# A change to a kernel

A Trainium2 kernel in Tile for eight cores. Each change is traced through the code before it is run; then its result is given, and at the end why.

## The inputs

From the reference program:

~~~python
kernel_name = 'mk_adaln_d2_jaxref_r8_0ebbdf'
~~~

The reference program's inputs, by name, type and shape, before any split over the cores:

~~~text
L0_attn_x: bfloat16 [8, 512, 128]
L0_attn_w_qkv: bfloat16 [384, 128]
L0_attn_w_out: bfloat16 [128, 128]
L0_attn_b_out: bfloat16 [128]
L0_ffn_gate_w: bfloat16 [8, 128]
L0_ffn_w1: bfloat16 [8, 128, 352]
L0_ffn_w2: bfloat16 [8, 352, 128]
L0_ffn_w3: bfloat16 [8, 128, 352]
L0_ffn_sw1: bfloat16 [128, 192]
L0_ffn_sw2: bfloat16 [192, 128]
L0_ffn_sw3: bfloat16 [128, 192]
L0_c: bfloat16 [8, 128]
L0_wmod: bfloat16 [128, 768]
L1_attn_wq_lat: bfloat16 [128, 32]
L1_attn_wk_lat: bfloat16 [128, 32]
L1_attn_wv_lat: bfloat16 [128, 32]
L1_attn_wq_heads: bfloat16 [32, 128]
L1_attn_wk_heads: bfloat16 [32, 128]
L1_attn_wv_heads: bfloat16 [32, 128]
L1_attn_w_proj: bfloat16 [128, 128]
L1_attn_b_proj: bfloat16 [128]
L1_ffn_Wr: bfloat16 [128, 8]
L1_ffn_W1: bfloat16 [8, 128, 128]
L1_ffn_W2: bfloat16 [8, 128, 128]
L1_c: bfloat16 [8, 128]
L1_wmod: bfloat16 [128, 768]
~~~

## The kernel

This version passes the check below. Parts that the changes do not touch are left out, as marked.

~~~python
import concourse.bass as bass
import concourse.tile as tile
from concourse import mybir
BF = mybir.dt.bfloat16
F32 = mybir.dt.float32
FR = mybir.dt.float32r
U32 = mybir.dt.uint32
I32 = mybir.dt.int32
AF = mybir.ActivationFunctionType
ALU = mybir.AluOpType
AX = mybir.AxisListType
ENG = mybir.EngineType
# ... lines 13 to 21 left out
def kernel(tc: tile.TileContext, ins: dict, outs: list) -> None:
    nc = tc.nc
    out = outs[0]
    V, S, P, G = nc.vector, nc.scalar, nc.tensor, nc.gpsimd
    with (
        tc.sbuf_pool(name="w", bufs=1) as wp,
        tc.sbuf_pool(name="a", bufs=2) as ap_,
        tc.psum_pool(name="ps", bufs=2) as pp,
        nc.allow_low_precision("bf16 matmul operands"),
        nc.allow_non_contiguous_dma("small parameter loads"),
    ):
        made = {}
        def W(name, shape, dt=BF):
            if name not in made:
                made[name] = wp.tile(shape, dt, name=name)
            return made[name]
        def T(name, shape, dt=BF, bufs=2):
            return ap_.tile(shape, dt, name=name, tag=name, bufs=bufs)
        def PS(name="m", shape=(128, 512), dt=F32):
            return pp.tile(list(shape), dt, name=name, tag=name, bufs={"m": 2, "s": 3}[name])
        def big():
            return PS("s", (128, 1024))
        x0 = W("x0", [128, 4, 128])
# ... lines 45 to 54 stand in the diff
        nc.sync.dma_start(out=wout[:], in_=ins["L0_attn_w_out"][:, :])
        brow = W("brow", [1, 2, 128])
        nc.sync.dma_start(out=brow[:, 0, :], in_=ins["L0_attn_b_out"].rearrange("(o d) -> o d", o=1))
        nc.sync.dma_start(out=brow[:, 1, :], in_=ins["L1_attn_b_proj"].rearrange("(o d) -> o d", o=1))
        gw = W("gw", [8, 128])
        nc.sync.dma_start(out=gw[:], in_=ins["L0_ffn_gate_w"][:, :])
        sw1 = W("sw1", [128, 256])
        sw3 = W("sw3", [128, 256])
        sw2 = W("sw2", [128, 2, 128])
        w1 = W("w1", [128, 8, 352])
        w3 = W("w3", [128, 8, 352])
        w2a = W("w2a", [128, 16, 128])
        w2b = W("w2b", [96, 8, 128])
        fw1 = W("fw1", [128, 8, 128])
        fw2 = W("fw2", [128, 8, 128])
        w2v = ins["L0_ffn_w2"]
        nc.sync.dma_start(out=sw2[:, 0, :], in_=ins["L0_ffn_sw2"][0:128, :])
        nc.sync.dma_start(out=sw2[0:64, 1, :], in_=ins["L0_ffn_sw2"][128:192, :])
        for c in range(2):
            nc.sync.dma_start(out=w2a[:, c * 8:c * 8 + 8, :],
                              in_=w2v[:, c * 128:c * 128 + 128, :].rearrange("e p d -> p e d"))
        nc.sync.dma_start(out=w2b[:], in_=w2v[:, 256:352, :].rearrange("e p d -> p e d"))
        nc.sync.dma_start(out=sw1[:, 0:192], in_=ins["L0_ffn_sw1"][:, :])
        nc.sync.dma_start(out=sw3[:, 0:192], in_=ins["L0_ffn_sw3"][:, :])
        nc.sync.dma_start(out=w1[:], in_=ins["L0_ffn_w1"].rearrange("e d h -> d e h"))
        nc.sync.dma_start(out=w3[:], in_=ins["L0_ffn_w3"].rearrange("e d h -> d e h"))
# ... lines 81 to 87 left out
        wr = W("wr", [128, 8])
        nc.sync.dma_start(out=wr[:], in_=ins["L1_ffn_Wr"][:, :])
        nc.sync.dma_start(out=fw1[:], in_=ins["L1_ffn_W1"].rearrange("e d f -> d e f"))
        nc.sync.dma_start(out=fw2[:], in_=ins["L1_ffn_W2"].rearrange("e f d -> f e d"))
        ident = W("ident", [128, 128])
# ... lines 93 to 96 left out
        G.affine_select(out=ident[:], in_=onesq[:], pattern=[[1, 128]], base=0,
                        channel_multiplier=-1, compare_op=ALU.is_equal, fill=0.0)
        pid_ = W("pid_", [128, 1], I32)
        G.iota(pid_[:], pattern=[[0, 1]], base=0, channel_multiplier=1)
        epsb = W("epsb", [128, 1], F32)
        V.memset(epsb[:], EPS)
        wpad = [W("wpad0", [128, 2, 16, 32], FR), W("wpad1", [128, 2, 16, 32])]
        wvT = [W("wvT0", [128, 128], FR), W("wvT1", [128, 128])]
        va = [W(f"va{i}", [128, 4, 16, 9]) for i in range(2)]
        V.memset(wpad[0][:].bitcast(F32), 0.0)
        V.tensor_copy(identf[:], ident[:])
        pcl = W("pcl", [128, 1], I32)
        rowq = W("rowq", [128, 1], F32)
        rows = W("rows", [128, 1], F32)
        rown = W("rown", [128, 1], F32)
        V.tensor_scalar(pcl[:], pid_[:], 24, None, op0=ALU.bitwise_and)
        V.tensor_scalar(rowq[:], pcl[:], 0.0, None, op0=ALU.is_equal)
# ... lines 114 to 127 stand in the diff
        G.affine_select(out=cmask[:], in_=onesq[:], pattern=[[1, 128]], base=0,
                        channel_multiplier=-1, compare_op=ALU.is_ge, fill=0.0)
        G.memset(wpad[1][:], 0.0)
        G.memset(va[1][:, :, :, 8:9], 1.0)
        G.memset(sw1[:, 192:256], 0.0)
        G.memset(sw3[:, 192:256], 0.0)
        G.memset(sw2[64:128, 1, :], 0.0)
        sc = W("sc", [128, 2])
        modc = W("modc", [128, 2, 6], F32)
        def modulation(L):
            ng = W("ng", [128, 2], F32)
            V.tensor_scalar(ng[:, L:L + 1], cc[:, L:L + 1], -1.0, 80.0, op0=ALU.mult, op1=ALU.min)
            S.activation(ng[:, L:L + 1], ng[:, L:L + 1], AF.Exp)
            V.tensor_scalar(ng[:, L:L + 1], ng[:, L:L + 1], 1.0, None, op0=ALU.add)
            V.reciprocal(ng[:, L:L + 1], ng[:, L:L + 1])
            V.tensor_tensor(sc[:, L:L + 1], ng[:, L:L + 1], cc[:, L:L + 1], op=ALU.mult)
            mps = PS()
            for i in range(6):
                P.matmul(mps[:, i:i + 1], wmod[L][:, i * 128:(i + 1) * 128], sc[:, L:L + 1], start=True, stop=True)
            V.tensor_copy(modc[:, L, :], mps[:, 0:6])
            for i in (1, 4):
                V.tensor_scalar(modc[:, L, i:i + 1], modc[:, L, i:i + 1], 1.0, None, op0=ALU.add)
        def layer_norm(xt, nt, scale, shift, hT, on_act):
            full = hT.dtype == FR
            dt = F32 if full else BF
            st = T("st", [128, 4, 6], F32)
            mv = T("mv", [128, 4, 2], F32)
            rs = T("rs", [128, 4], F32)
            for t in range(nt):
                V.bn_stats(st[:, t, :], xt[:, t, :])
                V.bn_aggr(mv[:, t, :], st[:, t, :])
            if on_act:
                S.activation(rs[:, 0:nt], mv[:, 0:nt, 1], AF.Ln, bias=epsb[:])
                S.activation(rs[:, 0:nt], rs[:, 0:nt], AF.Exp, scale=-0.5)
            else:
                ve = T("ve", [128, 4], F32)
                G.tensor_scalar(ve[:, 0:nt], mv[:, 0:nt, 1], EPS, None, op0=ALU.add)
                G.tensor_tensor(rs[:, 0:nt], ve[:, 0:nt], mhalf[:, 0:nt], op=ALU.pow)
            xh = T("xhf" if full else "xh", [128, 4 if full else 2, 128], dt, bufs=1 if full else 2)
            tp = PS("m", (128, 512), dt)
            for t in range(nt):
                V.tensor_scalar(xh[:, t, :], xt[:, t, :], mv[:, t, 0:1], rs[:, t:t + 1],
                                op0=ALU.subtract, op1=ALU.mult)
                P.transpose(tp[:, t * 128:(t + 1) * 128], xh[:, t, :], (identf if full else ident)[:])
            V.tensor_scalar(hT, tp[:, 0:nt * 128], scale, shift, op0=ALU.mult, op1=ALU.add)
        def pad(L, s, w):
            w = w.rearrange("p (h d) -> p h d", d=8)
            if s == 0:
                V.tensor_copy(wpad[L][:, 0, :, 0:16].rearrange("p h (c d) -> p h c d", c=2),
# ... lines 177 to 209 stand in the diff
                V.memset(z[:], 0.0)
                nk = 4 if L == 0 else t + 1
                for h in range(16):
                    g, j = divmod(h, 4)
                    r = slice(32 * j, 32 * j + 8)
                    s = PS()
                    P.matmul(s[:, 0:nk * 128], qk[0][r, g, t * 128:t * 128 + 128], qk[1][r, g, 0:nk * 128],
                             start=True, stop=True)
                    if L == 1:
                        V.tensor_tensor(s[:, t * 128:t * 128 + 128], s[:, t * 128:t * 128 + 128], nmaskq[:], op=ALU.add)
                    V.tensor_reduce(z[:, g, 32 * j + 8:32 * j + 9], s[:, 0:nk * 128], axis=AX.X, op=ALU.max)
                zt = PS()
                for g in range(4):
                    P.transpose(zt[:, g * 128:(g + 1) * 128], z[:, g, :], identf[:])
                d = qk[0][:, :, t * 128:t * 128 + 128]
                V.tensor_tensor(d, d, zt[:].rearrange("p (a b) -> p a b", a=4), op=ALU.add)
        def open_o(nt):
            o = PS()[:, 0:144 * nt]
# ... lines 228 to 236 stand in the diff
                        for a in range(2):
                            r = slice(64 * j0 + 32 * a, 64 * j0 + 32 * a + 32)
                            P.matmul(s[:, a * 512 + kk * 256:a * 512 + kk * 256 + 256],
                                     qk[1][r, g, kt * 128:(kt + 1) * 128], qk[0][r, g, q0 * 128:q0 * 128 + 256],
                                     start=True, stop=True)
                    p = T("p", [128, 1024], bufs=4)
                    S.activation(p[:], s[:], AF.Exp, scale=128 ** -0.5)
                    for a in range(2):
                        for t in range(2):
                            for kk in range(2):
                                c0 = a * 512 + kk * 256 + t * 128
                                P.matmul(o[:, t, 2 * pr + a, :], p[:, c0:c0 + 128], va[0][:, 2 * u + kk, 2 * pr + a, :],
                                         start=False, stop=u == 1 and kk == 1, skip_group_check=True)
                    yield
        def attn1(qk, q0, nt, o, safe):
            blocks, c = [], 0
            for kt in range(q0 + nt):
                f = max(kt, q0)
                blocks.append((kt, c, f))
                c += (q0 + nt - f) * 128
            for pr in range(8):
                g, j0 = divmod(pr, 2)
                s = big()
                for kt, c0, f in blocks:
                    w = (q0 + nt - f) * 128
                    for a in range(2):
                        r = slice(64 * j0 + 32 * a, 64 * j0 + 32 * a + 32)
                        P.matmul(s[:, a * 512 + c0:a * 512 + c0 + w], qk[1][r, g, kt * 128:(kt + 1) * 128],
                                 qk[0][r, g, f * 128:f * 128 + w], start=True, stop=True)
                def diag(x):
                    if nt == 2:
                        return x[:].rearrange("p (a b c) -> p a b c", a=2, b=2)[:, :, :, 0:128]
                    return x[:].rearrange("p (a b) -> p a b", a=2)[:, :, c - 128:c].unsqueeze(2)
                mshape = [128, 2, nt, 128]
                if safe:
                    for a in range(2):
                        dv = diag(s)[:, a]
                        V.tensor_tensor(dv, dv, nmask[:].unsqueeze(1).to_broadcast(mshape[:1] + mshape[2:]), op=ALU.add)
                p = T("p", [128, 1024], bufs=4)
                S.activation(p[:].rearrange("p (a b) -> p a b", a=2)[:, :, 0:c],
                             s[:].rearrange("p (a b) -> p a b", a=2)[:, :, 0:c], AF.Exp, scale=8 ** -0.5)
                if not safe:
                    dv = diag(p)
                    V.tensor_tensor(dv, dv, cmask[:].unsqueeze(1).unsqueeze(1).to_broadcast(mshape), op=ALU.mult)
                for a in range(2):
                    for t in range(nt):
                        bl = [b for b in blocks if b[2] <= q0 + t]
                        for i, (kt, c0, f) in enumerate(bl):
                            cc0 = a * 512 + c0 + (q0 + t - f) * 128
                            P.matmul(o[:, t, 2 * pr + a, :], p[:, cc0:cc0 + 128], va[1][:, kt, 2 * pr + a, :],
                                     start=False, stop=i == len(bl) - 1, skip_group_check=True)
                yield
        lst = W("lst", [128, 8, 16], F32)
        def project(L, o, t0, nt, wo, bo, xin, xout):
            n = nt * 128
            ls = lst[:, 4 * L + t0:4 * L + t0 + nt, :]
            V.tensor_scalar(ls, o[:, :, :, 8], 1e-37, None, op0=ALU.max)
            rc = T("rc", [128, 2, 16], F32)
            V.reciprocal(rc[:, 0:nt], ls)
            on = T("on", [128, 2, 128])
            V.tensor_tensor(on[:, 0:nt].rearrange("p t (h d) -> p t h d", d=8), o[:, :, :, 0:8],
                            rc[:, 0:nt].unsqueeze(3).to_broadcast([128, nt, 16, 8]), op=ALU.mult)
            tp = PS("m", (128, 512), BF)
            for t in range(nt):
                P.transpose(tp[:, t * 128:(t + 1) * 128], on[:, t, :], ident[:])
            oT = T("oT", [128, 256])
            V.tensor_copy(oT[:, 0:n], tp[:, 0:n])
            y = PS()
            P.matmul(y[:, 0:n], orow[:], bo[:, 0:n], start=True, stop=False, skip_group_check=True)
            for t in range(nt):
# ... lines 307 to 313 stand in the diff
            ls = T("ls", [128, 2, 8], F32)[:, 0:nt]
            V.tensor_copy(ls, lg[:, 0:nt * 8].rearrange("p (a b) -> p a b", b=8))
            v8 = T("v8", [128, 2, 8], F32)[:, 0:nt]
            ix = T("ix", [128, 2, 8], U32)[:, 0:nt]
            ex = T("ex", [128, 2, 8], F32)[:, 0:nt]
            ss = T("ss", [128, 2], F32)[:, 0:nt]
# ... lines 320 to 352 stand in the diff
                    S.activation(h3[0:rows], s[0:rows, 512:1024], AF.Copy)
                    G.tensor_tensor(gg[0:rows], sl[0:rows], h3[0:rows], op=ALU.mult)
# ... lines 355 to 421 stand in the diff
                    pass
        def weave(main, at):
            for k, _ in enumerate(main):
                for f in at.get(k, ()):
                    f()
        wos = [W(f"wos{i}", [128, 128]) for i in range(2)]
        bos = [W(f"bos{i}", [1, 2, 128]) for i in range(2)]
        gT = W("gT", [128, 8])
        gB = W("gB", [128, 4, 128], F32)
        def prep0():
            tps = PS("m", (128, 512), BF)
            for i in range(3):
                P.transpose(tps[:, i * 128:(i + 1) * 128], wqkv[:, i, :], ident[:])
            pad(0, 0, tps[:, 0:128])
            pad(0, 1, tps[:, 128:256])
            V.tensor_copy(wvT[0][:], tps[:, 256:384])
        def prep_gates():
            gps = PS()
            for L in range(2):
                for i, k in enumerate((2, 5)):
                    P.matmul(gps[:, (2 * L + i) * 128:(2 * L + i + 1) * 128],
                             sc[:, L:L + 1].to_broadcast([128, 128]),
                             wmod[L][:, k * 128:(k + 1) * 128], start=True, stop=True)
            gsg = W("gsg", [128, 512], F32)
            gbf = gB[:].rearrange("p a b -> p (a b)")
            V.tensor_scalar(gsg[:], gps[:], 0.0, -0.5, op0=ALU.is_ge, op1=ALU.add)
# ... lines 448 to 458 left out
            for e in range(0, 8, 4):
                G.tensor_tensor(w2b[:, e:e + 4], w2b[:, e:e + 4], gB[0:96, 1, :].unsqueeze(1).to_broadcast([96, 4, 128]),
                                op=ALU.mult)
            for t in range(2):
                G.tensor_tensor(bos[1][:, t, :], gB[0:1, 2, :], brow[:, 1, :], op=ALU.mult)
            G.tensor_tensor(wos[1][:], gB[:, 2, :], wproj[:], op=ALU.mult)
            G.tensor_tensor(fw2[:], fw2[:], gB[:, 3, :].unsqueeze(1).to_broadcast([128, 8, 128]), op=ALU.mult)
        def prep1():
            tp3 = PS("m", (128, 512), BF)
            P.transpose(tp3[:, 0:8], gw[:], ident[0:8, 0:8])
            P.transpose(tp3[0:96, 128:256], wlat[:].rearrange("p a b -> p (a b)"), ident[:])
            V.tensor_copy(gT[:], tp3[:, 0:8])
            latT = W("latT", [96, 128])
            V.tensor_copy(latT[:], tp3[0:96, 128:256])
            for i in range(3):
                p = PS()
                r = slice(32 * i, 32 * i + 32)
                P.matmul(p[:, 0:128], latT[r, :], whd[r, :], start=True, stop=True)
                if i < 2:
                    pad(1, i, p[:, 0:128])
                else:
                    V.tensor_copy(wvT[1][:], p[:, 0:128])
        xa = W("xa", [128, 4, 128], F32)
        xb = W("xb", [128, 4, 128], F32)
        xc = W("xc", [128, 4, 128], F32)
        yo1 = W("yo1", [128, 384])
        yo2 = W("yo2", [128, 130])
        qk0 = [W(f"qk0{s}", [128, 4, 512], FR) for s in range(2)]
# ... lines 487 to 556 stand in the diff
        def check(sl, col):
            lv, ov = lst[:, sl, :], okt[:].rearrange("p (a b) -> p a b", b=16)[:, sl, :]
            V.tensor_scalar(ov, lv, LMIN, None, op0=ALU.is_gt)
            V.scalar_tensor_tensor(ov, lv, LMAX, ov, op0=ALU.is_lt, op1=ALU.mult)
            V.tensor_reduce(yo2[:, 128 + col:129 + col], okt[:, sl.start * 16:sl.stop * 16], axis=AX.X, op=ALU.add)
        def store(ev, t0, nt):
            if nt == 1:
                nc.sync.dma_start(out=out[:, t0 * 128:(t0 + 1) * 128, :].rearrange("r p d -> p r d"), in_=ev[:, :, 0:128])
            else:
                for t in range(nt):
                    nc.sync.dma_start(out=out[:, (t0 + t) * 128:(t0 + t + 1) * 128, :].rearrange("r p d -> p r d"),
                                      in_=ev[:, :, t * 128:(t + 1) * 128])
        groups = [list(range(8))]
        def gather(ev, yo):
            with tc.collective(replica_groups=groups, shared_outs=[ev[:]], sems=1) as col:
                (recv,) = col.sems
                inc = col.remote_dma_broadcast_einops(ev[:], yo[:], remote_sem=recv, repeat="R p f -> S p R f")
                col.wait_inc(recv, 16, acquire=[ev[:]])
        def early():
            gather(ev1, yo1)
            store(ev1, 0, 3)
            check(slice(0, 7), 0)
        with tc.manual_schedule(engines={ENG.Activation}):
            modulation(0)
# ... lines 581 to 611 left out
~~~

## The check

Each version is built for the chip and then run in the instruction-level simulator with its race detector on. The run must end, and the outputs must be finite and agree with the reference within bounds. A version can fail by a data race, a semaphore race, a deadlock, NaN or inf, wrong values, a read of memory that it has not written, or a refusal by the build. The simulator fills memory that was never written with NaN and refuses most reads of bytes that still belong to an earlier tile. Tile gives a tile its slot at its first write; tiles of one tag take their slots in the order in which the code first writes them, while other ready work may be reordered; a deadlock over slots is found when the kernel is built.

## Change 1, to the kernel above

~~~diff
--- before.py
+++ after.py
@@ -45,10 +45,13 @@
         wqkv = W("wqkv", [128, 3, 128])
         cc = W("cc", [128, 2])
         wmod = [W(f"wmod{i}", [128, 768]) for i in range(2)]
+        xin = ins["L0_attn_x"][0].rearrange("(t p) d -> p t d", p=128)
+        S.preload_act_table_set("natural_log_exp_and_others")
+        nc.sync.dma_start(out=x0[:, 0:2], in_=xin[:, 0:2])
         nc.sync.dma_start(out=cc[:, 0:1], in_=ins["L0_c"].rearrange("o d -> d o"))
-        S.dma_start(out=x0[:], in_=ins["L0_attn_x"][0].rearrange("(t p) d -> p t d", p=128))
+        nc.sync.dma_start(out=wqkv[:], in_=ins["L0_attn_w_qkv"].rearrange("(t p) d -> p t d", p=128))
         nc.sync.dma_start(out=wmod[0][:], in_=ins["L0_wmod"][:, :])
-        S.dma_start(out=wqkv[:], in_=ins["L0_attn_w_qkv"].rearrange("(t p) d -> p t d", p=128))
+        nc.sync.dma_start(out=x0[:, 2:4], in_=xin[:, 2:4])
         nc.sync.dma_start(out=cc[:, 1:2], in_=ins["L1_c"].rearrange("o d -> d o"))
         nc.sync.dma_start(out=wmod[1][:], in_=ins["L1_wmod"][:, :])
         wout = W("wout", [128, 128])
@@ -114,14 +117,14 @@
         V.tensor_scalar(rows[:], pcl[:], 8.0, None, op0=ALU.is_equal)
         V.tensor_scalar(rown[:], rows[:], -1.0, None, op0=ALU.mult)
         orow = W("orow", [1, 128])
-        zrow = W("zrow", [1, 288])
+        zrow = W("zrow", [1, 512])
         V.memset(orow[:], 1.0)
         V.memset(zrow[:], 0.0)
         V.memset(va[0][:, :, :, 8:9], 1.0)
         mhalf = W("mhalf", [128, 8], F32)
         G.memset(mhalf[:], -0.5)
-        ebase = W("ebase", [128, 16], F32)
-        G.memset(ebase[:], 2.718281828459045)
+        half = W("half", [128, 16], F32)
+        G.memset(half[:], 0.5)
         iot = W("iot", [128, 8], F32)
         G.iota(iot[:], pattern=[[1, 8]], base=0, channel_multiplier=0,
                allow_small_or_imprecise_dtypes=True)
@@ -177,33 +180,37 @@
                               w.unsqueeze(2).to_broadcast([128, 16, 2, 8]))
             else:
                 V.tensor_copy(wpad[L][:, 1, :, 0:8], w)
-        def qkv(L, hT, t0, nt, qk, safe, act=()):
+        def values(L, hT, t0, nt):
             n = nt * 128
+            vps = PS()
+            for t in range(nt):
+                P.matmul(vps[:, t * 128:(t + 1) * 128], hT[:, t * 128:(t + 1) * 128], wvT[L][:], start=True, stop=True)
+            V.tensor_copy(va[L][:, t0:t0 + nt, :, 0:8], vps[:, 0:n].rearrange("p (t h d) -> p t h d", t=nt, d=8))
+        def wgrp(L, s, g):
+            return wpad[L][:, s, 4 * g:4 * g + 4, :].rearrange("p a b -> p (a b)")
+        def qk_tokens(L, hT, t0, qk, g0, ng, shift, k_act=False):
             lo = t0 * 128
-            for g in range(4):
-                p = big()
-                for s in (1, 0):
-                    P.matmul(p[:, s * 512:s * 512 + n], wpad[L][:, s, 4 * g:4 * g + 4, :].rearrange("p a b -> p (a b)"),
-                             hT, start=True, stop=True)
-                pq, pk = p[:, 0:n], p[:, 512:512 + n]
-                if g in act:
-                    S.activation(qk[1][:, g, lo:lo + n], pk, AF.Identity, bias=rown[:])
-                else:
-                    V.tensor_scalar(qk[1][:, g, lo:lo + n], pk, rown[:], None, op0=ALU.add)
-                if safe:
-                    V.tensor_scalar(qk[0][:, g, lo:lo + n], pq, rowq[:], None, op0=ALU.mult)
-                else:
-                    f = T("f", [128, 512], F32)
-                    V.tensor_scalar(f[:, 0:n], pq, rows[:], rowq[:], op0=ALU.mult, op1=ALU.add)
-                    V.tensor_tensor(qk[0][:, g, lo:lo + n], f[:, 0:n], pq, op=ALU.mult)
-                if g == 0:
-                    vps = PS()
-                    for t in range(nt):
-                        P.matmul(vps[:, t * 128:(t + 1) * 128], hT[:, t * 128:(t + 1) * 128], wvT[L][:],
-                                 start=True, stop=True)
-                    V.tensor_copy(va[L][:, t0:t0 + nt, :, 0:8],
-                                  vps[:, 0:n].rearrange("p (t h d) -> p t h d", t=nt, d=8))
-                yield
+            p = big()
+            for s in (1, 0):
+                for i in range(ng):
+                    P.matmul(p[:, s * 512 + i * 256:s * 512 + i * 256 + 256], wgrp(L, s, g0 + i), hT, start=True, stop=True)
+            pq, pk = (p[:, s * 512:s * 512 + 256 * ng] for s in range(2))
+            dq, dk = (qk[s][:, g0:g0 + ng, lo:lo + 256] for s in range(2))
+            r = lambda a: a.rearrange("p (a b) -> p a b", a=ng)
+            if shift == "none":
+                (S.copy if k_act else V.tensor_copy)(dk, r(pk))
+                V.tensor_copy(dq, r(pq))
+                return
+            if k_act:
+                S.activation(dk, r(pk), AF.Identity, bias=rown[:])
+            else:
+                V.tensor_scalar(dk, r(pk), rown[:], None, op0=ALU.add)
+            if shift == "max":
+                V.tensor_scalar(dq, r(pq), rowq[:], None, op0=ALU.mult)
+            else:
+                f = T("f", [128, 512], F32)[:, 0:256 * ng]
+                V.tensor_scalar(f, pq, rows[:], rowq[:], op0=ALU.mult, op1=ALU.add)
+                V.tensor_tensor(dq, r(f), r(pq), op=ALU.mult)
         def true_max(L, qk, tiles):
             for t in tiles:
                 z = T("z", [128, 4, 128], F32, bufs=1)
@@ -228,9 +235,9 @@
             P.matmul(o, orow[:], zrow[:, 0:144 * nt], start=True, stop=False, skip_group_check=True)
             return o.rearrange("p (t h d) -> p t h d", t=nt, d=9)
         def attn0(qk, q0, o, safe):
-            for pr in range(8):
-                g, j0 = divmod(pr, 2)
-                for u in range(2):
+            for u in range(2):
+                for pr in range(8):
+                    g, j0 = divmod(pr, 2)
                     s = big()
                     for kk in range(2):
                         kt = 2 * u + kk
@@ -307,7 +314,7 @@
                 P.matmul(y[:, t * 128:(t + 1) * 128], oT[:, t * 128:(t + 1) * 128], wo,
                          start=False, stop=t == nt - 1, skip_group_check=True)
             V.tensor_tensor(xout, y[:, 0:n].rearrange("p (t d) -> p t d", d=128), xin, op=ALU.add)
-        def route(hT, nt, gT, on_act):
+        def route(hT, nt, gT, exp_on):
             lg = PS()
             for t in range(nt):
                 P.matmul(lg[:, t * 8:(t + 1) * 8], hT[:, t * 128:(t + 1) * 128], gT, start=True, stop=True)
@@ -320,33 +327,51 @@
             for t in range(nt):
                 V.max(v8[:, t, :], ls[:, t, :])
             V.tensor_tensor(ex, ls, v8[:, :, 0:1].to_broadcast([128, nt, 8]), op=ALU.subtract)
-            if on_act:
-                S.activation(ex, ex, AF.Exp)
-            else:
-                G.tensor_tensor(ex, ebase[:, 0:nt * 8].rearrange("p (a b) -> p a b", b=8), ex, op=ALU.pow)
             for t in range(nt):
                 V.max_index(ix[:, t, :], v8[:, t, :], ls[:, t, :])
             fx = T("fx", [128, 2, 2], F32)[:, 0:nt]
             V.tensor_copy(fx, ix[:, :, 0:2])
             eq = T("eq", [128, 2, 2, 8], F32)[:, :, 0:nt]
-            for k in range(2):
-                V.tensor_tensor(eq[:, k], iot[:].unsqueeze(1).to_broadcast([128, nt, 8]),
-                                fx[:, :, k:k + 1].to_broadcast([128, nt, 8]), op=ALU.is_equal)
+            V.tensor_tensor(eq, iot[:].unsqueeze(1).unsqueeze(1).to_broadcast([128, 2, nt, 8]),
+                            fx.rearrange("p t k -> p k t").unsqueeze(3).to_broadcast([128, 2, nt, 8]), op=ALU.is_equal)
             V.tensor_tensor(eq[:, 0], eq[:, 0], eq[:, 1], op=ALU.add)
-            V.tensor_reduce(ss, ex, axis=AX.X, op=ALU.add)
-            V.reciprocal(ss, ss)
-            V.tensor_tensor(eq[:, 0], eq[:, 0], ex, op=ALU.mult)
-            cb = T("cb", [128, 2, 8], F32, bufs=3)[:, 0:nt]
-            V.tensor_tensor(cb, eq[:, 0], ss.unsqueeze(2).to_broadcast([128, nt, 8]), op=ALU.mult)
-            return cb
-        def ffn0(hT, cb, xin, xout):
+            def finish(out):
+                if exp_on == "exp":
+                    S.activation(ex, ex, AF.Exp)
+                else:
+                    S.activation(ex, ex, AF.Tanh, scale=0.5)
+                    den = T("den", [128, 2, 8], F32)[:, 0:nt]
+                    V.tensor_scalar(den, ex, -1.0, 1.0, op0=ALU.mult, op1=ALU.add)
+                    V.reciprocal(den, den)
+                    V.scalar_tensor_tensor(ex, ex, 1.0, den, op0=ALU.add, op1=ALU.mult)
+                V.tensor_reduce(ss, ex, axis=AX.X, op=ALU.add)
+                V.tensor_tensor(eq[:, 0], eq[:, 0], ex, op=ALU.mult)
+                V.reciprocal(ss, ss)
+                V.tensor_tensor(out, eq[:, 0], ss.unsqueeze(2).to_broadcast([128, nt, 8]), op=ALU.mult)
+            return finish
+        def scaled(hT, cb, nt, xs):
+            n = nt * 128
+            ne = 512 // n
+            for e in range(0, 8, ne):
+                p = PS()
+                for k in range(ne):
+                    for t in range(nt):
+                        P.matmul(p[:, k * n + t * 128:k * n + t * 128 + 128],
+                                 cb[:, t, e + k:e + k + 1].to_broadcast([128, 128]), ident[:], start=True, stop=True)
+                V.tensor_tensor(xs[:, e:e + ne, :], hT.unsqueeze(1).to_broadcast([128, ne, n]),
+                                p[:].rearrange("p (a b) -> p a b", a=ne), op=ALU.mult)
+        def open_y(n):
+            y = PS()[:, 0:n]
+            P.matmul(y, orow[:], zrow[:, 0:n], start=True, stop=False, skip_group_check=True)
+            return y
+        def ffn0(hT, xs, xin, xout, splits):
             def job(rows, chunks, split):
                 s = big()
-                for i, (a, b) in enumerate(chunks):
+                for i, (a, b, xe) in enumerate(chunks):
                     P.matmul(s[0:rows, i * 256:(i + 1) * 256], a, hT, start=True, stop=True)
-                    P.matmul(s[0:rows, 512 + i * 256:512 + (i + 1) * 256], b, hT, start=True, stop=True)
+                    P.matmul(s[0:rows, 512 + i * 256:512 + (i + 1) * 256], b, xe, start=True, stop=True)
                 sl = T("sl", [128, 512], bufs=3)
-                gg = T("gg", [128, 512], bufs=6)
+                gg = T("gg", [128, 512], bufs=4)
                 S.activation(sl[0:rows], s[0:rows, 0:512], AF.Silu)
                 if split:
                     h3 = T("h3c", [128, 512], bufs=3)
@@ -355,67 +380,65 @@
                 else:
                     V.tensor_tensor(gg[0:rows], sl[0:rows], s[0:rows, 512:1024], op=ALU.mult)
                 return gg
-            y = PS()
-            gg = job(128, [(sw1[:, c * 128:c * 128 + 128], sw3[:, c * 128:c * 128 + 128]) for c in range(2)], False)
-            for t in range(2):
-                for c in range(2):
-                    P.matmul(y[:, t * 128:t * 128 + 128], gg[:, c * 256 + t * 128:c * 256 + t * 128 + 128], sw2[:, c, :],
-                             start=c == 0, stop=c == 1)
-            V.tensor_tensor(xout, y[:, 0:256].rearrange("p (t d) -> p t d", d=128), xin, op=ALU.add)
-            yield
+            y = open_y(256)
+            jobs = [(128, [(sw1[:, c * 128:c * 128 + 128], sw3[:, c * 128:c * 128 + 128], hT, sw2[:, c, :]) for c in range(2)])]
             for e in range(0, 8, 2):
-                g3 = job(96, [(w1[:, e + k, 256:352], w3[:, e + k, 256:352]) for k in range(2)], True)
+                for k in range(2):
+                    jobs.append((128, [(w1[:, e + k, c * 128:(c + 1) * 128], w3[:, e + k, c * 128:(c + 1) * 128],
+                                        xs[:, e + k, :], w2a[:, 8 * c + e + k, :]) for c in range(2)]))
+                jobs.append((96, [(w1[:, e + k, 256:352], w3[:, e + k, 256:352], xs[:, e + k, :], w2b[:, e + k, :])
+                                  for k in range(2)]))
+            for ji, (rows, chunks) in enumerate(jobs):
+                gg = job(rows, [c[:3] for c in chunks], ji in splits)
+                for i, c in enumerate(chunks):
+                    for t in range(2):
+                        P.matmul(y[:, t * 128:t * 128 + 128], gg[0:rows, i * 256 + t * 128:i * 256 + t * 128 + 128], c[3],
+                                 start=False, stop=ji == len(jobs) - 1 and i == 1, skip_group_check=True)
                 yield
-                g12 = []
-                for k in range(2):
-                    g12.append(job(128, [(w1[:, e + k, c * 128:(c + 1) * 128], w3[:, e + k, c * 128:(c + 1) * 128])
-                                         for c in range(2)], False))
-                    yield
-                y = PS()
-                for k in range(2):
-                    for t in range(2):
-                        yy = y[:, (2 * k + t) * 128:(2 * k + t + 1) * 128]
-                        for c in range(2):
-                            P.matmul(yy, g12[k][:, c * 256 + t * 128:c * 256 + t * 128 + 128], w2a[:, 8 * c + e + k, :],
-                                     start=c == 0, stop=False)
-                        P.matmul(yy, g3[0:96, k * 256 + t * 128:k * 256 + t * 128 + 128], w2b[:, e + k, :],
-                                 start=False, stop=True)
-                for k in range(2):
-                    for t in range(2):
-                        V.scalar_tensor_tensor(xout[:, t, :], y[:, (2 * k + t) * 128:(2 * k + t + 1) * 128],
-                                               cb[:, t, e + k:e + k + 1], xout[:, t, :], op0=ALU.mult, op1=ALU.add)
-        def ffn1(hT, cb, nt, xin, xout, fast):
+            V.tensor_tensor(xout, y.rearrange("p (t d) -> p t d", d=128), xin, op=ALU.add)
+        def ffn1(xs, nt, xin, xout):
             n = nt * 128
-            acc = xin
             ne = 1024 // n
+            y = open_y(n)
             for e in range(0, 8, ne):
                 s = big()
                 q = T("q", [128, 1024])
                 r = T("r", [128, 1024])
                 for k in range(ne):
-                    P.matmul(s[:, k * n:(k + 1) * n], fw1[:, e + k, :], hT, start=True, stop=True)
-                for b in range(2):
-                    sl = slice(512 * b, 512 * b + 512)
-                    if fast:
-                        S.activation(r[:, sl], s[:, sl], AF.Relu)
-                        V.tensor_tensor(q[:, sl], r[:, sl], r[:, sl], op=ALU.mult)
-                    else:
-                        V.tensor_scalar(r[:, sl], s[:, sl], 0.0, None, op0=ALU.max)
-                        G.tensor_tensor(q[:, sl], r[:, sl], r[:, sl], op=ALU.mult)
-                    y = PS()
-                    me = ne // 2
-                    for k in range(me):
-                        for t in range(nt):
-                            c0 = k * n + t * 128
-                            P.matmul(y[:, c0:c0 + 128], q[:, 512 * b + c0:512 * b + c0 + 128],
-                                     fw2[:, e + me * b + k, :], start=True, stop=True)
-                    for k in range(me):
-                        ex = e + me * b + k
-                        for t in range(nt):
-                            c0 = k * n + t * 128
-                            V.scalar_tensor_tensor(xout[:, t, :] if ex == 7 else acc[:, t, :], y[:, c0:c0 + 128],
-                                                   cb[:, t, ex:ex + 1], acc[:, t, :], op0=ALU.mult, op1=ALU.add)
-                    yield
+                    P.matmul(s[:, k * n:(k + 1) * n], fw1[:, e + k, :], xs[:, e + k, :], start=True, stop=True)
+                S.activation(r[:], s[:], AF.Relu)
+                G.tensor_tensor(q[:], r[:], r[:], op=ALU.mult)
+                for k in range(ne):
+                    for t in range(nt):
+                        P.matmul(y[:, t * 128:t * 128 + 128], q[:, k * n + t * 128:k * n + t * 128 + 128],
+                                 fw2[:, e + k, :], start=False, stop=e + k == 7, skip_group_check=True)
+                yield
+            V.tensor_tensor(xout, y.rearrange("p (t d) -> p t d", d=128), xin, op=ALU.add)
+        def ffn1_last(hT, xin, xout):
+            s = big()
+            q = T("q", [128, 1024])
+            r = T("r", [128, 1024])
+            for k in range(8):
+                P.matmul(s[:, k * 128:(k + 1) * 128], fw1[:, k, :], hT, start=True, stop=True)
+            for b in range(2):
+                sl = slice(512 * b, 512 * b + 512)
+                S.activation(r[:, sl], s[:, sl], AF.Relu)
+                G.tensor_tensor(q[:, sl], r[:, sl], r[:, sl], op=ALU.mult) if b == 0 else \
+                    S.activation(q[:, sl], r[:, sl], AF.Square)
+            y = big()
+            for k in range(8):
+                P.matmul(y[:, k * 128:(k + 1) * 128], q[:, k * 128:(k + 1) * 128], fw2[:, k, :], start=True, stop=True)
+            cb = yield
+            ac = T("ac", [128, 2, 128], F32)
+            for k in range(8):
+                a = ac[:, k % 2, :]
+                if k == 1:
+                    V.tensor_scalar(a, y[:, k * 128:(k + 1) * 128], cb[:, 0, k:k + 1], None, op0=ALU.mult)
+                else:
+                    V.scalar_tensor_tensor(a, y[:, k * 128:(k + 1) * 128], cb[:, 0, k:k + 1], xin if k == 0 else a,
+                                           op0=ALU.mult, op1=ALU.add)
+            V.tensor_tensor(xout, ac[:, 0, :], ac[:, 1, :], op=ALU.add)
+            yield
         def drain(*gens):
             for g in gens:
                 for _ in g:
@@ -487,70 +510,92 @@
         qk1 = [W(f"qk1{s}", [128, 4, 512]) for s in range(2)]
         nmask = W("nmask", [128, 128])
         nmaskq = W("nmaskq", [128, 128])
+        xs0 = [W(f"xs0{i}", [128, 8, 256]) for i in range(2)]
+        xs1 = [W("xs10", [128, 8, 256]), W("xs11", [128, 8, 128])]
         def layers(safe, early_send=None):
-            hT = W("hTa", [128, 512], FR)
-            layer_norm(x0, 4, modc[:, 0, 1:2], modc[:, 0, 0:1], hT[:], True)
-            gq = qkv(0, hT[:], 0, 4, qk0, safe, () if safe else (0,))
-            hs, cbs = {}, {}
+            sh = "max" if safe else "self"
+            hT = [W(f"hTa{i}", [128, 256], FR) for i in range(2)]
+            def norm0(hf):
+                layer_norm(x0[:, 2 * hf:2 * hf + 2], 2, modc[:, 0, 1:2], modc[:, 0, 0:1], hT[hf][:], True)
+            def qk0g(hf, g, n):
+                return lambda: qk_tokens(0, hT[hf][:], 2 * hf, qk0, g, n, sh, k_act=hf == 0 and g == 0)
+            def v0(hf):
+                return lambda: values(0, hT[hf][:], 2 * hf, 2)
+            norm0(0)
+            qk0g(0, 0, 1)()
+            oA = open_o(2)
             if safe:
-                drain(gq)
+                norm0(1)
+                for f in (v0(0), v0(1), qk0g(0, 1, 1), qk0g(0, 2, 2), qk0g(1, 0, 2), qk0g(1, 2, 2)):
+                    f()
                 true_max(0, qk0, range(4))
+                at = {}
             else:
-                next(gq)
-            oA = open_o(2)
-            at = {} if safe else {0: [lambda: next(gq)], 2: [lambda: next(gq)],
-                                  3: [lambda: drain(gq)], 4: [lambda: modulation(1)], 6: [prep_gates], 9: [prep1]}
+                at = {0: [v0(0), qk0g(0, 1, 1)], 1: [lambda: norm0(1), qk0g(0, 2, 2)], 4: [qk0g(1, 0, 2), v0(1)], 5: [qk0g(1, 2, 2)],
+                      8: [lambda: modulation(1)], 9: [prep_gates]}
             weave(attn0(qk0, 0, oA, safe), at)
-            def projA():
-                project(0, oA, 0, 2, wos[0][:], bos[0][:].rearrange("p a b -> p (a b)"), x0[:, 0:2, :], xa[:, 0:2, :])
-            def normA():
-                hs[0] = W("h20", [128, 256])
-                layer_norm(xa[:, 0:2, :], 2, modc[:, 0, 4:5], modc[:, 0, 3:4], hs[0][:], False)
-            def routeA():
-                cbs[0] = route(hs[0][:], 2, gT[:], True)
+            h1, rt = {}, {}
+            def proj0(hf, o):
+                project(0, o, 2 * hf, 2, wos[0][:], bos[0][:].rearrange("p a b -> p (a b)"),
+                        x0[:, 2 * hf:2 * hf + 2, :], xa[:, 2 * hf:2 * hf + 2, :])
+            def norm1(hf):
+                h1[hf] = W(f"h2{hf}", [128, 256])
+                layer_norm(xa[:, 2 * hf:2 * hf + 2, :], 2, modc[:, 0, 4:5], modc[:, 0, 3:4], h1[hf][:], False)
+                rt[hf] = route(h1[hf][:], 2, gT[:], "tanh" if hf else "exp")
+            def mix0(hf):
+                cb = T("cb", [128, 2, 8])
+                rt[hf](cb[:])
+                scaled(h1[hf][:], cb, 2, xs0[hf][:])
             oB = open_o(2)
-            weave(attn0(qk0, 2, oB, safe), {1: [projA], 4: [normA], 8: [routeA]})
-            def projB():
-                project(0, oB, 2, 2, wos[0][:], bos[0][:].rearrange("p a b -> p (a b)"), x0[:, 2:4, :], xa[:, 2:4, :])
-                hs[1] = W("h21", [128, 256])
-                layer_norm(xa[:, 2:4, :], 2, modc[:, 0, 4:5], modc[:, 0, 3:4], hs[1][:], False)
-            def routeB():
-                cbs[1] = route(hs[1][:], 2, gT[:], False)
-            projB()
-            weave(ffn0(hs[0][:], cbs[0], xa[:, 0:2, :], xb[:, 0:2, :]), {4: [routeB]})
+            weave(attn0(qk0, 2, oB, safe), {0: [] if safe else [prep1], 1: [lambda: proj0(0, oA)], 4: [lambda: norm1(0)],
+                                            9: [lambda: mix0(0)]})
+            proj0(1, oB)
+            norm1(1)
+            weave(ffn0(h1[0][:], xs0[0], xa[:, 0:2, :], xb[:, 0:2, :], (3, 6, 9, 12)), {6: [lambda: mix0(1)]})
             def ln1(hf):
                 h = T("h3", [128, 256])
                 layer_norm(xb[:, 2 * hf:2 * hf + 2, :], 2, modc[:, 1, 1:2], modc[:, 1, 0:1], h[:], False)
-                drain(qkv(1, h[:], 2 * hf, 2, qk1, safe))
-            weave(ffn0(hs[1][:], cbs[1], xa[:, 2:4, :], xb[:, 2:4, :]), {1: [lambda: ln1(0)]})
+                for g in (0, 2):
+                    qk_tokens(1, h[:], 2 * hf, qk1, g, 2, "max" if safe else "none")
+                values(1, h[:], 2 * hf, 2)
+            weave(ffn0(h1[1][:], xs0[1], xa[:, 2:4, :], xb[:, 2:4, :], (3, 6, 9, 12)), {1: [lambda: ln1(0)]})
+            S.preload_act_table_set("natural_log_exp_and_others")
             bo1 = bos[1][:].rearrange("p a b -> p (a b)")
-            def post(o, t0, nt):
+            h4 = {}
+            def post(o, t0, nt, on_act):
                 project(1, o, t0, nt, wos[1][:], bo1, xb[:, t0:t0 + nt, :], xc[:, t0:t0 + nt, :])
-                h = T("h4", [128, 256])
-                layer_norm(xc[:, t0:t0 + nt, :], nt, modc[:, 1, 4:5], modc[:, 1, 3:4], h[:, 0:nt * 128], True)
-                return h, route(h[:, 0:nt * 128], nt, wr[:], True)
+                h4[t0] = T("h4", [128, 256])
+                layer_norm(xc[:, t0:t0 + nt, :], nt, modc[:, 1, 4:5], modc[:, 1, 3:4], h4[t0][:, 0:nt * 128], on_act)
+                rt[t0] = route(h4[t0][:, 0:nt * 128], nt, wr[:], "exp")
+            def mix1(t0, nt, xs):
+                cf = T("cf", [128, 2, 8], F32)[:, 0:nt]
+                rt[t0](cf)
+                cb = T("cb", [128, 2, 8])[:, 0:nt]
+                G.tensor_tensor(cb, cf, half[:, 0:nt * 8].rearrange("p (a b) -> p a b", b=8), op=ALU.pow)
+                scaled(h4[t0][:, 0:nt * 128], cb, nt, xs)
+            def y1(t0, nt):
+                return yo1[:, t0 * 128:(t0 + nt) * 128].rearrange("p (t d) -> p t d", d=128)
             if safe:
                 true_max(1, qk1, (0, 1))
             o1 = open_o(2)
-            weave(attn1(qk1, 0, 2, o1, safe), {})
-            ln1(1)
+            weave(attn1(qk1, 0, 2, o1, safe), {3: [lambda: ln1(1)]})
             if safe:
                 true_max(1, qk1, (2, 3))
             o2 = open_o(1)
-            r1 = []
-            weave(attn1(qk1, 2, 1, o2, safe), {2: [lambda: r1.append(post(o1, 0, 2))]})
+            weave(attn1(qk1, 2, 1, o2, safe), {1: [lambda: post(o1, 0, 2, False)], 6: [lambda: mix1(0, 2, xs1[0][:])]})
             o3 = open_o(1)
-            f1 = ffn1(r1[0][0][:], r1[0][1], 2, xc[:, 0:2, :], yo1[:, 0:256].rearrange("p (t d) -> p t d", d=128), False)
-            r2 = []
-            def f2():
-                h, cb = r2[0]
-                drain(ffn1(h[:, 0:128], cb, 1, xc[:, 2:3, :], yo1[:, 256:384].rearrange("p (t d) -> p t d", d=128), False))
-            weave(attn1(qk1, 3, 1, o3, safe), {0: [lambda: next(f1)], 1: [lambda: next(f1)], 2: [lambda: r2.append(post(o2, 2, 1)), lambda: next(f1)],
-                                               3: [lambda: drain(f1)], 5: [f2]})
+            weave(attn1(qk1, 3, 1, o3, safe), {0: [lambda: post(o2, 2, 1, False)],
+                                               2: [lambda: drain(ffn1(xs1[0], 2, xc[:, 0:2, :], y1(0, 2)))],
+                                               4: [lambda: mix1(2, 1, xs1[1][:])],
+                                               6: [lambda: drain(ffn1(xs1[1], 1, xc[:, 2:3, :], y1(2, 1)))]})
             if early_send:
                 early_send()
-            h, cb = post(o3, 3, 1)
-            drain(ffn1(h[:, 0:128], cb, 1, xc[:, 3:4, :], yo2[:, 0:128].rearrange("p (t d) -> p t d", d=128), True))
+            post(o3, 3, 1, True)
+            f = ffn1_last(h4[3][:, 0:128], xc[:, 3, :], yo2[:, 0:128])
+            next(f)
+            cf = T("cf", [128, 2, 8], F32)[:, 0:1]
+            rt[3](cf)
+            f.send(cf)
         ev1 = W("ev1", [128, 8, 384])
         ev2 = W("ev2", [128, 8, 130])
         okt = W("okt", [128, 128], F32)
~~~

### Trace

1. The hunks in the diff's order.
   - Loads: `x0` is split into `x0[:, 0:2]` and `x0[:, 2:4]`. All loads go to `nc.sync`, and a table preload is added.
   - Constants: `zrow` becomes `[1, 512]`, and `ebase` becomes `half` (0.5).
   - `qkv` is split into `values` (writes `va[L][:, t0:t0+nt, :, 0:8]`), `wgrp` and `qk_tokens` (tag `s`, writes `qk`).
   - `attn0`: `u` is now the outer loop and `pr` the inner one.
   - `route` returns `finish`, with a Tanh form. `scaled` and `open_y` are new (tag `m`).
   - `ffn0` accumulates all 13 jobs in one `y`, and `gg` goes from 6 to 4 bufs. `ffn1` accumulates too, and `ffn1_last` is new.
   - `layers`: new weave tables and new `xs0`/`xs1` tiles; `prep1` moves behind `oB`.

2. Loads. `norm0(0)` reads `x0[:, 0:2]`, written by the first DMA; `norm0(1)` reads `x0[:, 2:4]`, written by the later one. Together they cover token tiles 0 to 3. The rearranged `xin` keeps the partition on dim 0.

3. `zrow`. The largest reader is `zrow[:, 0:144 * nt]` with 288 columns, or `zrow[:, 0:n]` with n = 256. Both lie inside 512, and `V.memset(zrow[:], 0.0)` fills the whole row.

4. `half` is [128, 16], written by `G.memset(half[:], 0.5)` and read as `half[:, 0:nt * 8]`, at most 16 columns. The pow on GpSimd has SBUF operands only (`cb`, `cf`, `half`). This closes.

5. `qk_tokens`. With `ng` = 2, columns go to `s * 512 + i * 256`, so s = 0 fills bank 0 and s = 1 fills bank 1, with no output crossing 512 fp32. With `ng` = 1, only 256 columns per bank are written, and `pq`, `pk` read exactly `256 * ng`. Reads match writes.

6. `attn0` order. k now runs 0..15 with u = k // 8 and pr = k % 8. Reads at k:
   - k = 0: g = 0, kt = 0 and 1, `qk[1][r, 0, 0:256]`, `qk[0][r, 0, 0:256]`, then `va[0][:, 2 * u + kk, 2 * pr + a, :]` = tiles 0 and 1, heads 0 and 1, nine columns.
   - k = 2: g = 1.
   - k = 4: g = 2.
   - k = 8: kt = 2 and 3.

7. Who has written these by then, on the `safe=False` path? Before the weave stand only `norm0(0)`, `qk0g(0, 0, 1)()` and `oA = open_o(2)`. That gives `qk` group 0, tokens 0 to 255, which covers the score matmuls of k = 0.
   - Group 1 comes from entry 0, before k = 2.
   - Groups 2 and 3 come from entry 1, before k = 4.
   - The second token half comes from entries 4 and 5: groups 0 and 1 after k = 4, groups 2 and 3 after k = 5, all before k = 8.
   So the `qk` reads are covered.

8. Is `va[0]` covered at k = 0? `weave` is `for k, _ in enumerate(main): for f in at.get(k, ()): f()`. It advances the generator to its yield first and only then calls the entries of k. In `attn0` the `yield` stands after the `P.matmul(o[:, t, 2 * pr + a, :], p[:, c0:c0 + 128], va[0][...]` loops, at the depth of the inner loop body. Hence all eight value matmuls of k = 0 are issued before `v0(0)` in `at = {0: [v0(0), qk0g(0, 1, 1)], ...`.

9. Does another line write `va[0][:, 0:2, 0:2, 0:8]` first? The printed writes to `va[0]` are `V.memset(va[0][:, :, :, 8:9], 1.0)`, which is column 8 only, and the copy in `values`. The old code wrote it in `qkv` at `if g == 0`, run by `next(gq)` before the weave; that block is gone. `prep0` writes `wpad` and `wvT`, not `va`. The lines closing the main body are left out, so the call of `layers` is unseen, but the split between a safe path and a fast path with `early_send` shows that the fast path is the ordinary one.

10. Could Tile's reordering put the write ahead of the read? Dependences are taken from access history in the order traced. The k = 0 matmul is traced as a reader before the copy, so the copy becomes its write-after-read successor and must come later. The reader has only the column-8 memset as an earlier writer. Its moving operand therefore takes 8 never-written columns out of 9 for heads 0 and 1 on every schedule. Those bytes are NaN-filled.

11. Slots of tag `m` (2). `prep1` now stands at entry 0 of the second weave, with `oA` and `oB` both live, so `tp3` waits for the release of `oA`. The releasing reads are the Vector operations of `proj0(0, oA)` at entry 1. These need only `oA`, `lst`, `rc` and `on`, and only Activation is held in program order, so they may go ahead of `prep1`. No cycle is seen here. `project`'s own `tp` follows `tp3` and the three `p` tiles in tag order, and these recycle one slot.

12. `scaled`: `cb` broadcast as the stationary operand against `ident` puts cb[j] on every partition, with ne = 2 at n = 256 (512 columns) and ne = 4 at n = 128. It reads all of `p`, all of it written. `xs[:, e:e + ne, :]` covers 8 experts.

13. `ffn0`: `open_y` starts the bank with zeros over 256 columns, and later matmuls use `start=False`. The page on PSUM in the Trainium skill says a matmul without the first flag adds where the bit is set. The opening matmul covers all 128 partitions and 256 columns, so the sums hold. `y` keeps one `m` slot, and `mix0(1)` at entry 6 uses the other.

14. `ffn1_last`: both tiles are two banks and 8 × 128 columns fit. `ac` index 1 is first written at k = 1 by `tensor_scalar`, index 0 at k = 0 from `xin`. `f.send(cf)` resumes at `cb = yield` and stops at the last yield.

15. `safe` path: `v0(0)` and `v0(1)` run before `weave`, so only the fast path has the gap of step 8. Layer 1 calls `values` inside `ln1` before each `attn1` block that uses it: `ln1(0)` before `o1`, `ln1(1)` before `o2`.

16. Weighing: no build refusal or slot cycle shows in the printed lines. One certain fault stands: the first value matmuls of `attn0` on the fast path read `va[0]` before anything has written its value columns, whatever the schedule. The forecast is a read of never-written memory.

Verdict before the run: it reads memory that it has not written, or goes out of bounds (chance of passing: 4 in 100).

### Result

The version read memory that it had not written, or went out of bounds.

~~~text
concourse.bass_interp.WorkerFailure: Worker process crashed during simulation: 1 (exit code 1), 2 (exit code 1), 4 (exit code 1), 5 (exit code 1), 6 (exit code 1), 7 (exit code 1), 8 (exit code 1)
Worker 1 raised RuntimeError: Attempt to read data for sbuf tensor va0_169 (id: 37) accessed memory that's partially uninitialized
(The other workers' errors are in this exception's `raised`, and on stderr.)
~~~

## Trying a fix

Step 8 of the trace found this. The partially uninitialized `va0_169` of worker 1 is `va[0]`, whose value columns `v0(0)` fills one entry too late. A repair can issue `v0(0)` before the first `weave`; ahead of `open_o`, both paths share one call.

~~~diff
--- before.py
+++ after.py
@@ -524,13 +524,14 @@
             norm0(0)
             qk0g(0, 0, 1)()
+            v0(0)()
             oA = open_o(2)
             if safe:
                 norm0(1)
-                for f in (v0(0), v0(1), qk0g(0, 1, 1), qk0g(0, 2, 2), qk0g(1, 0, 2), qk0g(1, 2, 2)):
+                for f in (v0(1), qk0g(0, 1, 1), qk0g(0, 2, 2), qk0g(1, 0, 2), qk0g(1, 2, 2)):
                     f()
                 true_max(0, qk0, range(4))
                 at = {}
             else:
-                at = {0: [v0(0), qk0g(0, 1, 1)], 1: [lambda: norm0(1), qk0g(0, 2, 2)], 4: [qk0g(1, 0, 2), v0(1)], 5: [qk0g(1, 2, 2)],
+                at = {0: [qk0g(0, 1, 1)], 1: [lambda: norm0(1), qk0g(0, 2, 2)], 4: [qk0g(1, 0, 2), v0(1)], 5: [qk0g(1, 2, 2)],
                       8: [lambda: modulation(1)], 9: [prep_gates]}
             weave(attn0(qk0, 0, oA, safe), at)
~~~

Tiles 0 and 1 of `va[0]` get their value columns before k = 0 reads them, and tiles 2 and 3 still come from entry 4 before k = 8. The new `vps` takes an `m` slot while `oA` is not yet open, so no slot is added at the tightest point. The first fault stopped the run early, so a later one, such as a race or wrong values in the new routing or sums, may have been hidden; none shows in the printed lines. Chance of passing: 82 in 100.

The patched version passed the check.

The pass confirms that writing the value columns ahead of the first `weave` is enough; the patched version was not run on a chip. It cures the fault and keeps the rest of the change; it gives up only the placing of `v0(0)` behind trip k = 0. The safe path had no gap, so by the code a call in the `else` branch alone would also serve.

## Why change 1 failed

The deciding rule is in the code: `weave` runs entry k only after trip k has been traced up to its `yield`, so an entry cannot supply an operand of its own trip. In the old kernel, `next(gq)` before the weave ran the `if g == 0` copy, and that protected the read. A chip (not run) would be harmed: by the code, those matmuls multiply bytes that are not values, and the fast path does not repeat them.

The trace in hindsight. Step 8 holds and decided it, by setting `weave`'s advance-then-call order against the `yield` placed after the value matmuls; step 9 found no other writer and step 10 excluded a rescue by reordering.

Step 9 guessed at the left-out call of `layers`; the failing run bears out that the fast path runs, since step 15 finds no such gap on the safe path. The slot order of step 11 is borne out already by the failing version, which was built, where a deadlock over slots would be found. The patched version keeps `prep1` at entry 0 of the second weave and the `ffn0` accumulation of step 13.

To carry over. When work moves from before a woven generator into its callback table, check whether the weaver advances the generator before it calls the entry, and list who has written every operand of each trip by then. With this `weave`, only code before it, earlier trips, entries of earlier trips and the trip itself can have written what trip k reads before its `yield`.
